# A change to a kernel

A Trainium2 kernel in raw Bass. Each change is traced through the code before it is run; then its result is given, and at the end why.

## The inputs

From the reference program:

~~~python
kernel_name = 'mk_perceiver_d1_seqx_r4_75b70d'
~~~

The reference program's inputs, by name, type and shape:

~~~text
x: float32 [2, 256, 512]
ctx_2048: float32 [2, 4096, 512]
mask_BxSx4224_bf0: bool [2, 256, 1056]
L0_xattn_wq: float32 [512, 512]
L0_xattn_wk: float32 [512, 512]
L0_xattn_wv: float32 [512, 512]
L0_xattn_wo: float32 [512, 512]
L0_attn_wq: float32 [512, 512]
L0_attn_wk: float32 [512, 512]
L0_attn_wv: float32 [512, 512]
L0_attn_wo: float32 [512, 512]
L0_attn_fq1_w: float32 [32, 32]
L0_attn_fq1_b: float32 [32]
L0_attn_fq2_w: float32 [32, 32]
L0_attn_fq2_b: float32 [32]
L0_attn_fk1_w: float32 [32, 32]
L0_attn_fk1_b: float32 [32]
L0_attn_fk2_w: float32 [32, 32]
L0_attn_fk2_b: float32 [32]
L0_attn_norm_w: float32 [32]
L0_ffn_w_gate: float32 [2048, 512]
L0_ffn_w_up: float32 [2048, 512]
L0_ffn_w_down: float32 [512, 2048]
~~~

## The kernel

This version passes the check below. Parts that the changes do not touch are left out, as marked.

~~~python
import concourse.bass as bass
from concourse import mybir
from contextlib import ExitStack
import numpy as np
B, L, D = 2, 256, 512
KV = 4096
HEADS, DK = 16, 32
FF = 2048
P = 128
QT = L // P
T4 = B * QT
DC = D // P
CH = 512
KT = CH // P
# ... lines 15 to 17 left out
LN_EPS = 1e-5
Q_EPS = 1e-5
RMS_EPS = 1e-5
XSCALE = float(D) ** -0.5
LSCALE = float(DK) ** -0.5
# ... lines 23 to 28 stand in the diff
                    w_gate, w_up, w_down, out):
    fp32 = mybir.dt.float32
    f32r = mybir.dt.float32r
    bf16 = mybir.dt.bfloat16
# ... lines 33 to 43 left out
    with es:
        def sb(name, shape, dt):
            return es.enter_context(nc.sbuf_tensor(name, shape, dt))
        def sem(name):
            return es.enter_context(nc.semaphore(name))
# ... lines 49 to 51 left out
        def raw(ap):
            return ap.bitcast(fp32)
        Q_SLOT, KN_SLOT, VN_SLOT, HT_SLOT, W0_SLOT, W1_SLOT = range(6)
        qT = slot(Q_SLOT)
        knT = slot(KN_SLOT)
        vn = slot(VN_SLOT)
        hT = slot(HT_SLOT)
        w0 = slot(W0_SLOT)
        w1 = slot(W1_SLOT)
        kT = slot(HT_SLOT)
        vbuf = [slot(KN_SLOT), slot(VN_SLOT)]
        pT = [w0[0][:, :, 0:256], w0[1][:, :, 0:256]]
        x_sb = sb("x_sb", [P, T4, D], fp32)
        stage = sb("stage", [P, 2, KT, D], fp32)
        wst = sb("wst", [P, 4, 4 * D], fp32)
        acc = sb("acc", [P, T4, D], fp32)
# ... lines 68 to 78 stand in the diff
        mv = sb("mv", [P, T4, 2], fp32)
        vare = sb("vare", [P, T4], fp32)
        rstd = sb("rstd", [P, T4], fp32)
        mhalf = sb("mhalf", [P, T4], fp32)
        nmc = sb("nmc", [P, QT], fp32)
        nmax = sb("nmax", [P, B, 2, QT], fp32)
        mbias = sb("mbias", [P, QT], fp32)
        mdiff = sb("mdiff", [P, 2, QT], fp32)
        alpha = sb("alpha", [P, 2, QT], fp32)
        rsum = sb("rsum", [P, 2, QT], fp32)
        lsum = sb("lsum", [P, B, QT], fp32)
        lres = sb("lres", [P, B, QT], fp32)
        asum = sb("asum", [P, UNITS], fp32)
        wmean = sb("wmean", [P, 3], fp32)
        wtot = sb("wtot", [P, 3], fp32)
        thr = sb("thr", [P, 2, 3], fp32)
# ... lines 95 to 100 stand in the diff
        amax = sb("amax", [P, T4], fp32)
        qsc = sb("qsc", [P, T4], fp32)
        rsc = sb("rsc", [P, T4], fp32)
        zmax = sb("zmax", [P, 4, T4], fp32)
        ps = es.enter_context(nc.psum_tensor("ps", [P, 8, 512], fp32))
        half = [ps[:, 0:4, :], ps[:, 4:8, :]]
        S = ps[:, 4:6, :]
        PV = ps[:, 6:8, :]
        TPb = ps[:, 0:2, :].rearrange("p a (k q) -> p (a k) q", q=256)
        def bank16(n):
            return ps[:, n:n + 2, :].rearrange("p a n -> p (a n)").bitcast(bf16)
        consts_loaded = sem("consts_loaded")
        x_loaded = [sem(f"x_loaded{n}") for n in range(T4)]
        small_loaded = sem("small_loaded")
        w_loaded = [sem(f"w_loaded{n}") for n in range(4)]
# ... lines 116 to 124 left out
        full = sem("full")
        hi_done = sem("hi_done")
        lo_done = sem("lo_done")
# ... lines 128 to 153 left out
        acc_done = sem("acc_done")
        lrec = sem("lrec")
        a_norm = sem("a_norm")
        x_upd = sem("x_upd")
# ... lines 158 to 169 stand in the diff
        ls_lo = sem("ls_lo")
        lo_full = sem("lo_full")
        o_copied = sem("o_copied")
        o_sq = sem("o_sq")
        ss_full = sem("ss_full")
        o_root = sem("o_root")
        o_rec = sem("o_rec")
        o_norm = sem("o_norm")
        o_hi = sem("o_hi")
        o_lo = sem("o_lo")
        q_amax = sem("q_amax")
# ... lines 181 to 207 left out
        XSRC = [wst[:, n, :].rearrange("p (t d) -> p t d", t=4) for n in range(4)]
        h_sb = acc
        T, PA, PB, PX, U = "transpose", "product, transposed", "product", "product into x", "unit"
        R1 = [(T, XSRC[0], None, w0),
              (T, h_sb, None, hT),
              (T, XSRC[1], None, w1),
              (PA, w0, hT, qT),
              (T, XSRC[2], None, w0),
              (PA, w1, hT, knT),
              (PB, hT, w0, vn),
              (T, XSRC[3], None, w1)]
        R2 = [(T, XSRC[0], None, qT),
              (U, 10, None, None),
              (T, acc, None, kT),
              (T, XSRC[1], None, knT),
              (T, XSRC[2], None, w0),
              (PX, kT, w1, None),
              (U, 11, None, None),
# ... lines 226 to 240 stand in the diff
            return sum(1 if r[0] == U else 4 for r in ROUNDS[:n])
        def splits_before(n):
            return sum(4 for r in ROUNDS[:n] if r[0] in (T, PA, PB))
        def xupds_before(n):
            return sum(4 for r in ROUNDS[:n] if r[0] == PX)
        def banks_free(pe, n, m):
            if n >= 2:
                kind, unit = ROUNDS[n - 2][:2]
                if kind == U:
                    pe.wait_ge(ffn_ev, unit + 1)
                elif kind == PX:
                    pe.wait_ge(x_upd, xupds_before(n - 2) + m + 1)
                else:
                    pe.wait_ge(lo_done, splits_before(n - 2) + m + 1)
        def split(pe, n):
            pe.wait_ge(lo_done, splits_before(n + 1))
        def round_pe(pe, n, tile_ready=None):
            kind, a, b, _ = ROUNDS[n]
            dst = half[n % 2]
            if kind == U:
                banks_free(pe, n, 3)
                for blk in range(16):
                    last = nc.tensor.transpose(bank16(4 * (n % 2))[:, blk * P:(blk + 1) * P],
                                               tern[:, a % 2, blk * P:(blk + 1) * P], identb[:, :])
                last.then_inc(full, 1)
            elif kind == T and tile_ready is not None:
                done, before = tile_ready
                for t in range(T4):
                    pe.wait_ge(done, before + t + 1)
                    for c in range(DC):
                        if t == 0:
                            banks_free(pe, n, c)
                        last = nc.tensor.transpose(dst[:, c, t * P:(t + 1) * P], a[:, t, c * P:(c + 1) * P], ident)
                        if t == T4 - 1:
                            last.then_inc(full, 1)
            elif kind == T:
                for c in range(DC):
                    banks_free(pe, n, c)
                    for t in range(4):
                        last = nc.tensor.transpose(dst[:, c, t * P:(t + 1) * P], a[:, t, c * P:(c + 1) * P],
                                                   ident)
                    last.then_inc(full, 1)
            else:
                for m in range(4):
                    banks_free(pe, n, m)
                    for c in range(DC):
                        for j, (u, v) in enumerate(((0, 0), (0, 1), (1, 0))):
                            last = nc.tensor.matmul(dst[:, m, :], a[u][:, c, m * P:(m + 1) * P], b[v][:, c, :],
                                                    start=(c == 0 and j == 0), stop=(c == DC - 1 and j == 2))
                    last.then_inc(full, 1)
        def round_act(act, n):
            kind, a, _, dst = ROUNDS[n]
            if kind == PX:
                return
            if kind == U:
                act.wait_ge(full, fulls_before(n) + 1)
                nc.scalar.activation(wt8[:, a, :], bank16(4 * (n % 2)), ACT.Copy, saturate=False).then_inc(ffn_ev, 1)
                return
            for m in range(4):
                act.wait_ge(full, fulls_before(n) + m + 1)
                nc.scalar.copy(dst[0][:, m, :], half[n % 2][:, m, :]).then_inc(hi_done, 1)
        def round_dve(dve, n):
            kind, _, _, dst = ROUNDS[n]
            if kind in (U, PX):
                return
            for m in range(4):
                dve.wait_ge(hi_done, splits_before(n) + m + 1)
                nc.vector.tensor_tensor(dst[1][:, m, :], half[n % 2][:, m, :], raw(dst[0][:, m, :]), ALU.subtract)\
                    .then_inc(lo_done, 1)
# ... lines 310 to 313 left out
        def layer_norm(dve, which, n=None, done=None):
            def normalise(t):
                dve.wait_ge(ln_rs, T4 * which + t + 1)
                nc.vector.tensor_scalar(h_sb[:, t, :], x_sb[:, t, :], mv[:, t, 0:1], rstd[:, t:t + 1],
                                        ALU.subtract, ALU.mult).then_inc(h_ready, 1)
            for t in range(T4):
                if which == 0:
                    dve.wait_ge(x_loaded[t], 16)
                else:
                    dve.wait_ge(full, fulls_before(n) + t + 1)
                    nc.vector.tensor_tensor(x_sb[:, t, :], x_sb[:, t, :], half[n % 2][:, t, :], ALU.add).then_inc(x_upd, 1)
                    dve.wait_ge(x_upd, T4 * (which - 1) + t + 1)
                nc.vector.bn_stats(bn[:, t, :], x_sb[:, t, :]).then_inc(ln_bn, 1)
                dve.wait_ge(ln_bn, T4 * which + t + 1)
                nc.vector.bn_aggr(mv[:, t, :], bn[:, t, :]).then_inc(ln_mv, 1)
                dve.wait_ge(ln_mv, T4 * which + t + 1)
                nc.vector.tensor_scalar(vare[:, t:t + 1], mv[:, t, 1:2], LN_EPS, None, ALU.add).then_inc(ln_ve, 1)
                if t:
                    normalise(t - 1)
            normalise(T4 - 1)
# ... lines 334 to 349 left out
        def butterfly(eng, t, s, lo, hi, done):
            w = 8 >> s
            src, dst = ((Y0[t % 2], Y1), (Y1, Y0[t % 2]))[s % 2]
            src = src.rearrange("p (a two w n) -> p a two w n", two=2, w=w, n=P)[:, :, :, :, lo:hi]
            dst = dst.rearrange("p (a two w n) -> p a two w n", two=2, w=w, n=P)[:, :, :, :, lo:hi]
            eng.tensor_tensor(dst[:, :, 0, :, :], src[:, :, 0, :, :], src[:, :, 1, :, :], ALU.add).then_inc(done, 1)
            eng.tensor_tensor(dst[:, :, 1, :, :], src[:, :, 0, :, :], src[:, :, 1, :, :], ALU.subtract).then_inc(done, 1)
        @block.sync
        def _(sp):
            for t in range(T4):
                sp.dma_start(x_sb[:, t, :], x_v[:, t, :]).then_inc(x_loaded[t], 16)
            for n, w in enumerate((xwq, xwk, xwv, xwo)):
                sp.dma_start(XSRC[n], w.rearrange("(t p) d -> p t d", p=P)).then_inc(w_loaded[n], 16)
                if n == 0:
                    sp.dma_start(cst[:, :], consts).then_inc(consts_loaded, 16)
# ... lines 365 to 370 left out
            def load_unit(j):
                if j < 4:
                    sp.wait_ge(full, fulls_before((1, 3, 5, 8)[j]))
                else:
                    sp.wait_ge(ffn_tern, j - 3)
                sp.dma_start(wst[:, j % 4, :].rearrange("p (t h) -> p t h", h=unit_v[j].shape[2]), unit_v[j])\
                    .then_inc(w_loaded[j % 4], 16)
# ... lines 378 to 387 left out
            for n, w in enumerate((awq, awk, awv, awo)):
                sp.wait_ge(ffn_tern, 9 + n)
                sp.dma_start(XSRC[n], w.rearrange("(t p) d -> p t d", p=P)).then_inc(w_loaded[n], 16)
# ... lines 391 to 395 left out
        def _(pool):
            nc.gpsimd.memset(fwn[:, :, :], 0.0).then_inc(pool_init, 1)
# ... lines 398 to 401 left out
            for f, (w, bias) in enumerate(((fq1_w, fq1_b), (fq2_w, fq2_b), (fk1_w, fk1_b), (fk2_w, fk2_b))):
                for m in range(4):
                    pool.dma_start(fwn[32 * m:32 * m + 32, f, 32 * m:32 * m + 32], w).then_inc(small_loaded, 16)
                    pool.dma_start(fb[32 * m:32 * m + 32, f:f + 1], bias.rearrange("(p a) -> p a", a=1))\
                        .then_inc(small_loaded, 16)
            for m in range(4):
                pool.dma_start(nwc[32 * m:32 * m + 32, :], norm_w.rearrange("(p a) -> p a", a=1)).then_inc(small_loaded, 16)
            def value_low(k, par):
                pool.wait_ge(v_hi, k + 1)
                nc.gpsimd.tensor_tensor(vbuf[par][1], stage[:, par, :, :], raw(vbuf[par][0]), ALU.subtract)\
                    .then_inc(v_lo, 1)
            with pool.Fori(0, B * CPB // 2) as i:
# ... lines 414 to 419 stand in the diff
                    if s == 0:
                        pool.wait_ge(y_copied, t + 1)
                    if 4 * t + s:
                        pool.wait_ge(bfly_p, 2 * (4 * t + s))
                    butterfly(nc.gpsimd, t, s, VCOLS, P, bfly_p)
        @block.tensor
        def _(pe):
            pe.wait_ge(consts_loaded, 16)
            for n in range(N1):
                if n in (0, 2, 4, 7):
                    pe.wait_ge(w_loaded[(0, 2, 4, 7).index(n)], 16)
                if n in (3, 5, 6):
                    split(pe, {3: 1, 5: 2, 6: 4}[n])
                round_pe(pe, n, tile_ready=(h_ready, 0) if n == 1 else None)
            PASS = ((0, 0), (0, 1), (1, 0))
# ... lines 435 to 478 left out
            def totals(n):
                pe.wait_ge(pool_init, 3)
                pe.wait_ge(ffn_abs, 4 * (n + 1))
                nc.tensor.matmul(ps[:, 4, 0:UNITS], ones[:, :], asum[:, :], start=True, stop=True).then_inc(ffn_tot, 1)
# ... lines 483 to 527 left out
            step(1, 15, 1, last_chunk=True, unit=9)
            pe.wait_ge(pT_lo, NSTEP)
            pe.wait_ge(acc_done, NSTEP - 1)
            pe.wait_ge(v_lo, B * CPB)
            weigh(vbuf[1], KT, 0)
# ... lines 533 to 602 stand in the diff
                    last = nc.tensor.transpose(bank16(0)[:, c * 512 + t * P:c * 512 + (t + 1) * P],
                                               hq[:, t, c * P:(c + 1) * P], identb[:, :])
            last.then_inc(hqT_full, 1)
            pe.wait_ge(diag_ready, T4)
            for t in range(T4):
                last = nc.tensor.matmul(ps[:, 2, t * P:(t + 1) * P], ones[:, :], probs[:, 1, t * P:(t + 1) * P],
# ... lines 609 to 647 left out
        def _(act):
            for n in range(N1):
                round_act(act, n)
            def magnitudes(j, place, loaded, spare=0):
                act.wait_ge(w_loaded[place], loaded)
# ... lines 653 to 658 left out
            def value_high(k, par, load, waited):
                act.wait_ge(ctx_loaded[par], load)
                act.wait_ge(pv_done, waited)
                nc.scalar.copy(vbuf[par][0], stage[:, par, :, :]).then_inc(v_hi, 1)
            def softmax(g, par, n):
                act.wait_ge(bias_ready, g + 1)
                for q in range(QT):
                    last = nc.scalar.activation(probs[:, q, 0:n], S[:, q, 0:n], ACT.Exp, bias=mbias[:, q:q + 1],
                                                scale=XSCALE, accum_out=rsum[:, par, q:q + 1])
                last.then_inc(probs_ready, 1)
                act.wait_ge(diff_ready, g + 1)
                nc.scalar.activation(alpha[:, par, :], mdiff[:, par, :], ACT.Exp, scale=XSCALE).then_inc(alpha_ready, 1)
            def keys_high(k):
                act.wait_ge(kT_full, k + 1)
                for s in range(2):
                    nc.scalar.copy(kT[0][:, 2 * s:2 * s + 2, :], half[0][:, 2 * s:2 * s + 2, :]).then_inc(kT_hi, 1)
            def probs_high(g, kts):
                act.wait_ge(pT_full, g + 1)
                nc.scalar.copy(pT[0][:, 0:kts, :], TPb[:, 0:kts, :]).then_inc(pT_hi, 1)
# ... lines 678 to 713 left out
            step(11, 1, 96, 12, unit=6, mags=(10, 2, 64))
            step(12, 0, 112, 13, unit=7, mags=(11, 3, 64))
            step(13, 1, 112, 14)
            step(14, 0, 128, 15, unit=8)
# ... lines 718 to 758 stand in the diff
            act.wait_ge(rb_full, 1)
            nc.scalar.copy(rb, ps[:, 2, :]).then_inc(rb_done, 1)
            for i in range(FC):
                act.wait_ge(g_scaled, i + 1)
                nc.scalar.activation(stage[:, 1, i % 4, :], gsc[:, i % 4, :], ACT.Silu).then_inc(g_act, 1)
            def transform_in(t):
# ... lines 765 to 769 left out
                nc.scalar.copy(Y0[t % 2], half[0].rearrange("p a n -> p (a n)")).then_inc(y_copied, 1)
            transform_in(0)
            for t in range(T4):
# ... lines 773 to 780 left out
                nc.scalar.copy(zT, bank16(4).rearrange("p (i n) -> p i n", i=FC)).then_inc(zT_done, 1)
        @block.vector
        def _(dve):
# ... lines 784 to 786 left out
            nc.vector.tensor_copy(identb[:, :], ident).then_inc(inits, 1)
# ... lines 788 to 791 left out
            nc.vector.memset(epsc[:, :], RMS_EPS).then_inc(inits, 1)
            nc.vector.memset(rndc[:, :], ROUND).then_inc(inits, 1)
            dve.wait_ge(full, fulls_before(2))
            nc.vector.memset(acc[:, :, :], 0.0).then_inc(inits, 1)
            dve.wait_ge(inits, 7)
            def thresholds(n):
# ... lines 798 to 801 left out
                nc.vector.tensor_scalar(wmean[:, :], wtot[:, :], 1.0 / (FF * D), Q_EPS, ALU.mult, ALU.max).then_inc(ffn_mean, 1)
                dve.wait_ge(ffn_mean, n + 1)
                nc.vector.tensor_scalar(thr[:, 0, :], wmean[:, :], 0.5, None, ALU.mult).then_inc(ffn_thr, 1)
                nc.vector.tensor_scalar(thr[:, 1, :], wmean[:, :], -0.5, None, ALU.mult).then_inc(ffn_thr, 1)
# ... lines 806 to 817 left out
            def running_max(b, g, par, old, n):
# ... lines 819 to 823 left out
                nc.vector.tensor_scalar(mbias[:, :], nmax[:, b, par, :], XSCALE, None, ALU.mult).then_inc(bias_ready, 1)
# ... lines 825 to 832 left out
            def accumulate(b, g, par):
                dve.wait_ge(alpha_ready, g + 1)
                nc.vector.tensor_tensor(lsum[:, b, :], lsum[:, b, :], alpha[:, par, :], ALU.mult).then_inc(lscaled, 1)
                dve.wait_ge(lscaled, 2 * g + 1)
                nc.vector.tensor_tensor(lsum[:, b, :], lsum[:, b, :], rsum[:, par, :], ALU.add).then_inc(lscaled, 1)
# ... lines 838 to 857 left out
            def normalise(b):
                nc.vector.reciprocal(lres[:, b, :], lsum[:, b, :]).then_inc(lrec, 1)
# ... lines 860 to 878 left out
            def running_max_(b, g, par, old, n):
# ... lines 880 to 884 left out
                nc.vector.tensor_scalar(mbias[:, :], nmax[:, b, par, :], XSCALE, None, ALU.mult).then_inc(bias_ready, 1)
# ... lines 886 to 900 left out
            normalise(0)
            step(1, 14, 0, unit=(8, 2, 0, 0))
            step(1, 15, 1, more=False, unit=(9, 2, 1, 1))
            ternary(10, 2, 2, 0)
# ... lines 905 to 953 stand in the diff
            nc.vector.tensor_scalar(rsc[:, :], amax[:, :], Q_EPS, 1.0 / QB, ALU.max, ALU.mult).then_inc(q_clip, 1)
            dve.wait_ge(q_clip, 1)
            nc.vector.reciprocal(qsc[:, :], rsc[:, :]).then_inc(q_rec, 1)
            dve.wait_ge(q_rec, 1)
            for t in range(T4):
                nc.vector.tensor_scalar(h_sb[:, t, :], h_sb[:, t, :], qsc[:, t:t + 1], ROUND, ALU.mult, ALU.add).then_inc(q_rnd, 1)
            for t in range(T4):
                dve.wait_ge(q_rnd, t + 1)
                nc.vector.tensor_scalar(hq[:, t, :], h_sb[:, t, :], ROUND, QB - 1, ALU.subtract, ALU.min).then_inc(hq_ready, 1)
            for t in range(T4):
                nc.vector.tensor_scalar(probs[:, 1, t * P:(t + 1) * P], ident, rsc[:, t:t + 1], wmean[:, 0:1], ALU.mult,
                                        ALU.mult).then_inc(diag_ready, 1)
            dve.wait_ge(rb_done, 1)
            for i in range(FC + 1):
                if i < FC:
# ... lines 969 to 971 left out
                    nc.vector.tensor_tensor(gsc[:, i % 4, :], ps[:, 2 * (i % 4), :], rb, ALU.mult).then_inc(g_scaled, 1)
# ... lines 973 to 977 left out
            nc.vector.tensor_scalar(zmax[:, 3, :], rsc[:, :], wmean[:, 1:2], float(FF) ** -0.5, ALU.mult, ALU.mult).then_inc(z_t, 1)
            dve.wait_ge(z_t, 1)
            def finish(t):
                dve.wait_ge(dn_full, t + 1)
                nc.vector.scalar_tensor_tensor(out=x_sb[:, t, :], in0=ps[:, 6 + t % 2, :], scalar=zmax[:, 1, t:t + 1],
                                               in1=x_sb[:, t, :], op0=ALU.mult, op1=ALU.add).then_inc(y_out, 1)
            for t in range(T4):
# ... lines 985 to 997 left out
                nc.vector.reciprocal(zmax[:, 2, t:t + 1], zmax[:, 1, t:t + 1]).then_inc(z_amax, 1)
# ... lines 999 to 1001 left out
                nc.vector.tensor_scalar(zmax[:, 1, t:t + 1], zmax[:, 1, t:t + 1], wmean[:, 2:3], 1.0 / QB, ALU.mult, ALU.mult)\
# ... lines 1003 to 1008 left out
                nc.vector.tensor_scalar(zq, Y0[t % 2], ROUND, QB - 1, ALU.subtract, ALU.min).then_inc(z_ready, 1)
            finish(T4 - 1)
_INS = ["x", "ctx_2048", "L0_xattn_wq", "L0_xattn_wk", "L0_xattn_wv", "L0_xattn_wo",
        "L0_attn_wq", "L0_attn_wk", "L0_attn_wv", "L0_attn_wo", "L0_attn_fq1_w", "L0_attn_fq1_b", "L0_attn_fq2_w",
        "L0_attn_fq2_b", "L0_attn_fk1_w", "L0_attn_fk1_b", "L0_attn_fk2_w", "L0_attn_fk2_b", "L0_attn_norm_w",
        "L0_ffn_w_gate", "L0_ffn_w_up", "L0_ffn_w_down"]
def constants():
    n = np.arange(P)
# ... lines 1017 to 1026 stand in the diff
    nc = bacc.Bacc("TRN2", target_bir_lowering=False, num_devices=1)
    arrays, args = {}, []
    given = [(n, np.ascontiguousarray(inputs[n])) for n in _INS]
    given.insert(2, ("consts", constants()))
    for name, a in given:
        arrays[f"in_{name}"] = a
        args.append(nc.dram_tensor(f"in_{name}", a.shape, mybir.dt.from_np(a.dtype), kind="ExternalInput").ap())
    o = nc.dram_tensor("out_x", (B, L, D), mybir.dt.float32, kind="ExternalOutput").ap()
# ... lines 1035 to 1037 left out
~~~

## The check

Each version is built for the chip and then run in the instruction-level simulator with its race detector on. The run must end, and the outputs must be finite and agree with the reference within bounds. A version can fail by a data race, a semaphore race, a deadlock, NaN or inf, wrong values, a read of memory that it has not written, or a refusal by the build. The simulator fills memory that was never written with NaN and refuses most reads of bytes that still belong to an earlier tile.

## Change 1, to the kernel above

~~~diff
--- before.py
+++ after.py
@@ -23,6 +23,7 @@
 QB = 128.0
 ROUND = 12582912.0
 LOWEST = -3.0e38
+CW = 7 * P + 2 * HEADS - DC
 UNITS = 12
 def perceiver_layer(nc, x, ctx, consts, xwq, xwk, xwv, xwo, awq, awk, awv, awo,
                     fq1_w, fq1_b, fq2_w, fq2_b, fk1_w, fk1_b, fk2_w, fk2_b, norm_w,
@@ -68,11 +69,12 @@
         probs = sb("probs", [P, QT, CH], fp32)
         wt8 = sb("wt8", [P, UNITS, 4 * D], fp8)
         tern = sb("tern", [P, 2, 4 * D], bf16)
-        cst = sb("cst", [P, 6 * P], fp32)
+        cst = sb("cst", [P, CW], fp32)
         ident = cst[:, 0:P]
         hada = cst[:, P:2 * P]
-        smask = cst[:, 2 * P:5 * P]
-        heads = cst[:, 5 * P:6 * P]
+        smask = cst[:, 2 * P:3 * P]
+        spread = cst[0:HEADS, 3 * P:7 * P]
+        gather = cst[:, 7 * P:CW]
         identb = sb("identb", [P, P], bf16)
         ones = sb("ones", [P, P], fp32)
         bn = sb("bn", [P, T4, 6], fp32)
@@ -95,6 +97,7 @@
         epsc = sb("epsc", [P, 1], fp32)
         rndc = sb("rndc", [P, 1], fp32)
         fb = sb("fb", [P, 4], fp32)
+        fbs = sb("fbs", [P, 1], fp32)
         nwc = sb("nwc", [P, 1], fp32)
         fwn = sb("fwn", [P, 4, P], fp32)
         fwT = sb("fwT", [P, 2, 4, P], f32r)
@@ -158,12 +161,21 @@
         fw_full = sem("fw_full")
         fw_hi = sem("fw_hi")
         fw_lo = sem("fw_lo")
-        f1_full = sem("f1_full")
-        f2_full = sem("f2_full")
-        f1_done = sem("f1_done")
-        f_prod = sem("f_prod")
-        f_hi = sem("f_hi")
-        f_lo = sem("f_lo")
+        fq_full = sem("fq_full")
+        fk_full = sem("fk_full")
+        fq_bias = sem("fq_bias")
+        fk_bias = sem("fk_bias")
+        q_prod = sem("q_prod")
+        k_prod = sem("k_prod")
+        qm_zero = sem("qm_zero")
+        qm_hi = sem("qm_hi")
+        qm_lo = sem("qm_lo")
+        k_hi = sem("k_hi")
+        k_lo = sem("k_lo")
+        bias_scaled = sem("bias_scaled")
+        table = sem("table")
+        bc_full = sem("bc_full")
+        ls_off = sem("ls_off")
         ls_full = sem("ls_full")
         ls_mask = sem("ls_mask")
         ls_hi = sem("ls_hi")
@@ -226,15 +238,24 @@
               (T, h_sb, None, hT),
               (PB, hT, w0, vn),
               (PA, qT, hT, w0),
-              (PA, knT, hT, w1),
-              (T, XSRC[3], None, knT)]
-        R3 = [(PX, qT, knT, None)]
+              (PA, knT, hT, w1)]
+        R3 = [(T, XSRC[3], None, w0),
+              (PX, None, w0, None)]
         Q1T, K1T, V1 = w0, w1, vn
-        smT = [[p[:, :, 0:3 * P] for p in w] for w in (w0, w1)]
+        K2T = w1
+        Qm = qT
+        smT = [[p[:, 0:3, :] for p in w] for w in (knT, hT)]
+        BLOCKS = ((0, 0), (1, 1), (0, 1))
+        f1q, f1k, prodQ, prodK = (stage[:, 0, r, :].rearrange("p (a n) -> p a n", a=2) for r in range(4))
+        masked = stage[:, 1, :, :].rearrange("p (a b) n -> p a b n", a=2)
         osq = wst[:, 0, :].rearrange("p (e n) -> p e n", e=4)
-        ort = wst[:, 1, :].rearrange("p (e n) -> p e n", e=4)
-        orc = wst[:, 2, :].rearrange("p (e n) -> p e n", e=4)
-        Q2T, K2T = qT, hT
+        ort = wst[0:HEADS, 1, 0:B * L].rearrange("p (b n) -> p b n", b=B)
+        orr = wst[0:HEADS, 1, B * L:2 * B * L].rearrange("p (b n) -> p b n", b=B)
+        onorm = wst[:, 2, :].rearrange("p (e n) -> p e n", e=4)
+        def o_part(b, h, v):
+            if b == 0:
+                return (knT, hT)[h][v][:, 3, :].rearrange("p (e n) -> p e n", e=2)
+            return qT[v][:, 2 * h:2 * h + 2, 0:L]
         ROUNDS = R1 + R2 + R3
         N1, N2 = len(R1), len(R1) + len(R2)
         def fulls_before(n):
@@ -414,6 +435,35 @@
                 for s in range(2):
                     value_low(2 * i + s, s)
             inverse_root(pool, 1)
+            pool.wait_ge(full, fulls_before(N2 - 1))
+            for v in range(2):
+                nc.gpsimd.memset(raw(Qm[v]), 0.0).then_inc(qm_zero, 1)
+            pool.wait_ge(qm_zero, 2)
+            def maps_split(u):
+                b, e = u // 4, u % 4
+                cols = slice(b * L, (b + 1) * L)
+                pool.wait_ge(k_prod, u + 1)
+                nc.gpsimd.tensor_copy(K2T[0][:, e, cols], prodK[:, u % 2, :]).then_inc(k_hi, 1)
+                pool.wait_ge(k_hi, u + 1)
+                nc.gpsimd.tensor_tensor(K2T[1][:, e, cols], prodK[:, u % 2, :], raw(K2T[0][:, e, cols]), ALU.subtract)\
+                    .then_inc(k_lo, 1)
+                pool.wait_ge(qm_hi, u + 1)
+                pool.wait_ge(k_lo, u + 1)
+                for m in range(4):
+                    rows = slice(32 * m, 32 * m + 32)
+                    place = slice(u % 2 * L, (u % 2 + 1) * L)
+                    nc.gpsimd.tensor_tensor(Qm[1][rows, m, place], prodQ[rows, u % 2, :], raw(Qm[0][rows, m, place]),
+                                            ALU.subtract).then_inc(qm_lo, 1)
+                    pool.wait_ge(qm_lo, 4 * u + m + 1)
+            maps_split(0)
+            maps_split(1)
+            for u in range(7):
+                if u < 6:
+                    maps_split(u + 2)
+                b, e = u // 4, u % 4
+                pool.wait_ge(o_copied, u + 1)
+                nc.gpsimd.tensor_tensor(osq[:, e, b * L:(b + 1) * L], acc[:, e, b * L:(b + 1) * L],
+                                        acc[:, e, b * L:(b + 1) * L], ALU.mult).then_inc(o_sq, 1)
             inverse_root(pool, 2)
             for t in range(T4):
                 for s in range(4):
@@ -533,70 +583,123 @@
             pe.wait_ge(ffn_ev, 10)
             for n in range(N1, N2):
                 kind, r = ROUNDS[n][0], n - N1
-                if r in (0, 3, 4, 11):
-                    pe.wait_ge(w_loaded[(0, 3, 4, 11).index(r)], 16 * 5)
+                if r in (0, 3, 4):
+                    pe.wait_ge(w_loaded[(0, 3, 4).index(r)], 16 * 5)
                 if kind == U:
                     pe.wait_ge(ffn_tern, ROUNDS[n][1] + 1)
                 if r in (5, 8):
                     split(pe, N1 + {5: 2, 8: 7}[r])
+                if r == 8:
+                    pe.wait_ge(fw_lo, 1)
                 round_pe(pe, n, tile_ready={2: (a_norm, 0), 7: (h_ready, T4)}.get(r))
-            pe.wait_ge(small_loaded, 16 * 36)
-            split(pe, N2 - 2)
-            for f in range(4):
-                last = nc.tensor.transpose(ps[:, 0, f * P:(f + 1) * P], fwn[:, f, :], ident)
-            last.then_inc(fw_full, 1)
-            pe.wait_ge(fw_lo, 1)
-            split(pe, N2 - 1)
-            for s, src in enumerate((Q1T, K1T)):
-                if s:
-                    pe.wait_ge(f_prod, 4)
-                for e in range(4):
+                if r == 6:
+                    pe.wait_ge(small_loaded, 16 * 36)
+                    for f in range(4):
+                        last = nc.tensor.transpose(ps[:, 2, f * P:(f + 1) * P], fwn[:, f, :], ident)
+                    last.then_inc(fw_full, 1)
+            def feature_maps(u):
+                b, e = u // 4, u % 4
+                for s, (src, ready, done) in enumerate(((Q1T, q_prod, fq_full), (K1T, k_prod, fk_full))):
+                    if u:
+                        pe.wait_ge(ready, u)
+                    elif s:
+                        split(pe, N2 - 1)
+                    else:
+                        split(pe, N2 - 2)
                     for f in range(2):
-                        for j, (u, v) in enumerate(PASS):
-                            last = nc.tensor.matmul(ps[:, 4 * f + e, :], fwT[:, u, 2 * s + f, :], src[v][:, e, :],
-                                                    start=(j == 0), stop=(j == 2))
-                        last.then_inc((f1_full, f2_full)[f], 1)
-            pe.wait_ge(f_lo, 2)
-            pe.wait_ge(f_prod, 8)
+                        for j, (p, q) in enumerate(PASS):
+                            last = nc.tensor.matmul(ps[:, 6 + s, f * L:(f + 1) * L], fwT[:, p, 2 * s + f, :],
+                                                    src[q][:, e, b * L:(b + 1) * L], start=(j == 0), stop=(j == 2))
+                    last.then_inc(done, 1)
             def lin_scores(u):
-                e, b = u // 2, u % 2
-                if u >= 1:
+                b, e = u // 4, u % 4
+                pe.wait_ge(k_lo, u + 1)
+                pe.wait_ge(qm_lo, 4 * u + 4)
+                if u:
                     pe.wait_ge(ls_mask, u)
-                for m in range(4):
-                    rows = slice(32 * m, 32 * m + 32)
-                    for t in range(2):
-                        for j, (p, q) in enumerate(PASS):
-                            last = nc.tensor.matmul(ps[:, m, 256 * t:256 + 128 * t],
-                                                    K2T[p][rows, e, b * L + t * P:b * L + (t + 1) * P],
-                                                    Q2T[q][rows, e, b * L + t * P:(b + 1) * L],
-                                                    start=(j == 0), stop=(j == 2), tile_position=(32 * m, 0))
+                    pe.wait_ge(ls_lo, 2 * u - 1)
+                for n, (kt, qt) in enumerate(BLOCKS):
+                    for j, (p, q) in enumerate(PASS):
+                        last = nc.tensor.matmul(ps[:, n, :], K2T[p][:, e, b * L + kt * P:b * L + (kt + 1) * P],
+                                                Qm[q][:, :, u % 2 * L + qt * P:u % 2 * L + (qt + 1) * P],
+                                                start=(j == 0), stop=(j == 2))
                 last.then_inc(ls_full, 1)
             def lin_out(u):
-                e, b = u // 2, u % 2
-                pe.wait_ge(ls_lo, u + 1)
-                if u >= 2:
-                    pe.wait_ge(o_copied, u - 1)
+                b, e = u // 4, u % 4
+                pe.wait_ge(ls_lo, 2 * u + 2)
+                if u:
+                    pe.wait_ge(o_copied, u)
                 cols = slice(e * P, (e + 1) * P)
-                for m in range(4):
-                    dst = ps[:, 4 + 2 * (u % 2) + m // 2, (m % 2) * L:(m % 2 + 1) * L]
-                    for j, (p, q) in enumerate(PASS):
-                        nc.tensor.matmul(dst, V1[p][:, 2 * b, cols], smT[u % 2][q][:, m, 0:2 * P], start=(j == 0), stop=False)
-                    for j, (p, q) in enumerate(PASS):
-                        last = nc.tensor.matmul(dst[:, P:2 * P], V1[p][:, 2 * b + 1, cols], smT[u % 2][q][:, m, 2 * P:3 * P],
-                                                start=False, stop=(j == 2))
+                for bank, terms in ((4, ((0, 0),)), (5, ((0, 2), (1, 1)))):
+                    for i, (kt, n) in enumerate(terms):
+                        for j, (p, q) in enumerate(PASS):
+                            last = nc.tensor.matmul(ps[:, bank, :], V1[p][:, 2 * b + kt, cols], smT[u % 2][q][:, n, :],
+                                                    start=(i == 0 and j == 0), stop=(i == len(terms) - 1 and j == 2))
                 last.then_inc(lo_full, 1)
+            def sum_squares(u):
+                b, e = u // 4, u % 4
+                pe.wait_ge(o_sq, u + 1)
+                if u == 4:
+                    pe.wait_ge(o_norm, 2)
+                nc.tensor.matmul(ps[0:HEADS, 3, 0:L], gather[:, DC * (3 - e):DC * (3 - e) + HEADS],
+                                 osq[:, e, b * L:(b + 1) * L], start=(e == 0), stop=(e == 3)).then_inc(ss_full, 1)
+            def spread_root(b, h, bank):
+                pe.wait_ge(o_rec, b + 1)
+                for e in (2 * h, 2 * h + 1):
+                    last = nc.tensor.matmul(ps[:, bank, e % 2 * L:(e % 2 + 1) * L], spread[:, e * P:(e + 1) * P], orr[:, b, :],
+                                            start=True, stop=True)
+                last.then_inc(bc_full, 1)
+            def transpose_out_weight(h):
+                for c in (2 * h, 2 * h + 1):
+                    if h:
+                        pe.wait_ge(lo_done, splits_before(N2) + c - 1)
+                    for t in range(4):
+                        last = nc.tensor.transpose(ps[:, 6 + c % 2, t * P:(t + 1) * P], XSRC[3][:, t, c * P:(c + 1) * P], ident)
+                    last.then_inc(full, 1)
+            def out_product(m):
+                b, q0 = m // QT, m % QT * P
+                for c in range(DC):
+                    for j, (u, v) in enumerate(PASS):
+                        last = nc.tensor.matmul(ps[:, m, :], o_part(b, c // 2, u)[:, c % 2, q0:q0 + P], w0[v][:, c, :],
+                                                start=(c == 0 and j == 0), stop=(c == DC - 1 and j == 2))
+                last.then_inc(full, 1)
+            feature_maps(0)
+            feature_maps(1)
             lin_scores(0)
             for u in range(8):
+                if u < 6:
+                    feature_maps(u + 2)
+                if u == 6:
+                    pe.wait_ge(w_loaded[3], 16 * 5)
+                    pe.wait_ge(q_prod, 8)
+                    pe.wait_ge(k_prod, 8)
+                    transpose_out_weight(0)
+                if u == 7:
+                    transpose_out_weight(1)
+                    for v in (4, 5):
+                        sum_squares(v)
                 if u < 7:
                     lin_scores(u + 1)
+                if 1 <= u < 5:
+                    sum_squares(u - 1)
+                if u in (5, 6):
+                    if u == 6:
+                        pe.wait_ge(o_norm, 1)
+                    spread_root(0, u - 5, 3)
                 lin_out(u)
+            sum_squares(6)
             pe.wait_ge(ls_mask, 8)
-            for e in range(4):
-                pe.wait_ge(o_sq, e + 1)
-                nc.tensor.matmul(ps[:, e, :], heads, osq[:, e, :], start=True, stop=True).then_inc(ss_full, 1)
+            pe.wait_ge(ls_lo, 16)
+            pe.wait_ge(o_lo, 2)
+            split(pe, N2)
+            out_product(0)
+            sum_squares(7)
+            out_product(1)
+            for h in range(2):
+                spread_root(1, h, 6 + h)
             pe.wait_ge(o_lo, 4)
-            pe.wait_ge(o_copied, 8)
-            round_pe(pe, N2)
+            out_product(2)
+            out_product(3)
             pe.wait_ge(hq_ready, T4)
             for c in range(DC):
                 for t in range(T4):
@@ -718,41 +821,77 @@
             step(15, 1, 128, 16, more=False, unit=9)
             for n in range(N1, N2):
                 round_act(act, n)
-            act.wait_ge(fw_full, 1)
-            nc.scalar.copy(fwT[:, 0, :, :], ps[:, 0, :].rearrange("p (f n) -> p f n", f=4)).then_inc(fw_hi, 1)
-            for s in range(2):
-                dst = (Q2T, K2T)[s]
-                for e in range(4):
-                    act.wait_ge(f1_full, 4 * s + e + 1)
-                    if s:
-                        act.wait_ge(f_prod, e + 1)
-                    nc.scalar.activation(stage[:, 0, e, :], ps[:, e, :], ACT.Identity, bias=fb[:, 2 * s:2 * s + 1])\
-                        .then_inc(f1_done, 1)
-                act.wait_ge(f_prod, 4 * s + 4)
-                nc.scalar.copy(dst[0], stage[:, 1, :, :]).then_inc(f_hi, 1)
+                if ROUNDS[n][:2] == (U, 11):
+                    act.wait_ge(fw_full, 1)
+                    nc.scalar.copy(fwT[:, 0, :, :], ps[:, 2, :].rearrange("p (f n) -> p f n", f=4)).then_inc(fw_hi, 1)
+            def maps_bias(u):
+                for src, dst, bias, scale, given, used, done in (
+                        (6, f1q, fbs[:, 0:1], LSCALE, fq_full, q_prod, fq_bias), (7, f1k, fb[:, 2:3], 1.0, fk_full, k_prod, fk_bias)):
+                    act.wait_ge(given, u + 1)
+                    if u >= 2:
+                        act.wait_ge(used, u - 1)
+                    nc.scalar.activation(dst[:, u % 2, :], ps[:, src, 0:L], ACT.Identity, bias=bias, scale=scale)\
+                        .then_inc(done, 1)
+            def queries_high(u):
+                act.wait_ge(q_prod, u + 1)
+                if u >= 2:
+                    act.wait_ge(ls_full, u - 1)
+                for m in range(4):
+                    rows = slice(32 * m, 32 * m + 32)
+                    last = nc.scalar.copy(Qm[0][rows, m, u % 2 * L:(u % 2 + 1) * L], prodQ[rows, u % 2, :])
+                last.then_inc(qm_hi, 1)
+            def scores_high(u):
+                act.wait_ge(ls_full, u + 1)
+                if u >= 2:
+                    act.wait_ge(lo_full, u - 1)
+                nc.scalar.copy(smT[u % 2][0][:, 2, :], ps[:, 2, :]).then_inc(ls_off, 1)
+                act.wait_ge(ls_mask, u + 1)
+                nc.scalar.copy(smT[u % 2][0][:, 0:2, :], masked[:, u % 2, :, :]).then_inc(ls_hi, 1)
             def out_copy(u):
-                e, b = u // 2, u % 2
+                b, e = u // 4, u % 4
                 act.wait_ge(lo_full, u + 1)
                 for m in range(4):
                     rows = slice(32 * m, 32 * m + 32)
-                    last = nc.scalar.copy(acc[rows, e, b * L:(b + 1) * L],
-                                          ps[rows, 4 + 2 * (u % 2) + m // 2, (m % 2) * L:(m % 2 + 1) * L])
+                    last = nc.scalar.copy(acc[rows, e, b * L:(b + 1) * L].rearrange("p (a n) -> p a n", a=2),
+                                          ps[rows, 4:6, m * P:(m + 1) * P])
                 last.then_inc(o_copied, 1)
-                if b:
-                    act.wait_ge(o_copied, u + 1)
-                    nc.scalar.activation(osq[:, e, :], acc[:, e, :], ACT.Square).then_inc(o_sq, 1)
+            def root(b):
+                act.wait_ge(ss_full, 4 * b + 4)
+                nc.scalar.activation(ort[:, b, :], ps[0:HEADS, 3, 0:L], ACT.Sqrt, scale=1.0 / DK, bias=epsc[0:HEADS, 0:1])\
+                    .then_inc(o_root, 1)
+            def out_high(b, h):
+                act.wait_ge(o_norm, 2 * b + h + 1)
+                nc.scalar.copy(o_part(b, h, 0), onorm[:, 2 * h:2 * h + 2, b * L:(b + 1) * L]).then_inc(o_hi, 1)
+            nc.scalar.activation(ort[:, 1, 0:1], epsc[0:HEADS, 0:1], ACT.Sqrt).then_inc(table, 1)
+            act.wait_ge(table, 1)
+            act.wait_ge(bias_scaled, 1)
+            maps_bias(0)
+            act.wait_ge(qm_zero, 2)
+            queries_high(0)
+            maps_bias(1)
+            queries_high(1)
+            scores_high(0)
             for u in range(8):
-                act.wait_ge(ls_mask, u + 1)
-                nc.scalar.copy(smT[u % 2][0], stage[:, u % 2, :, 0:3 * P]).then_inc(ls_hi, 1)
-                if u:
-                    out_copy(u - 1)
-            out_copy(7)
-            for e in range(4):
-                act.wait_ge(ss_full, e + 1)
-                nc.scalar.activation(ort[:, e, :], ps[:, e, :], ACT.Sqrt, scale=1.0 / DK, bias=epsc[:, 0:1]).then_inc(o_root, 1)
-            for e in range(4):
-                act.wait_ge(o_norm, e + 1)
-                nc.scalar.copy(qT[0][:, e, :], orc[:, e, :]).then_inc(o_hi, 1)
+                if u < 6:
+                    maps_bias(u + 2)
+                    queries_high(u + 2)
+                if u >= 6:
+                    for c in (2 * u - 12, 2 * u - 11):
+                        act.wait_ge(full, fulls_before(N2) + c + 1)
+                        nc.scalar.copy(w0[0][:, c, :], ps[:, 6 + c % 2, :]).then_inc(hi_done, 1)
+                if u < 7:
+                    scores_high(u + 1)
+                if u == 4:
+                    root(0)
+                if u >= 6:
+                    out_high(0, u - 6)
+                out_copy(u)
+                if u == 7:
+                    act.wait_ge(o_copied, 8)
+                    nc.scalar.activation(osq[:, 3, L:2 * L], acc[:, 3, L:2 * L], ACT.Square).then_inc(o_sq, 1)
+            root(1)
+            for h in range(2):
+                out_high(1, h)
             act.wait_ge(hqT_full, 1)
             act.wait_ge(hq_ready, T4)
             nc.scalar.copy(hqT, bank16(0).rearrange("p (c n) -> p c n", c=DC)).then_inc(hqT_done, 1)
@@ -905,49 +1044,75 @@
             ternary(11, 2, 3, 1)
             accumulate(B - 1, NSTEP - 1, 1)
             normalise(1)
+            dve.wait_ge(small_loaded, 16 * 36)
+            nc.vector.tensor_scalar(fbs[:, :], fb[:, 0:1], LSCALE, None, ALU.mult).then_inc(bias_scaled, 1)
             for n in range(N1, N2):
                 round_dve(dve, n)
                 if ROUNDS[n][0] == PX:
                     layer_norm(dve, 1, n)
-            dve.wait_ge(fw_hi, 1)
-            nc.vector.tensor_tensor(fwT[:, 1, :, :], ps[:, 0, :].rearrange("p (f n) -> p f n", f=4), raw(fwT[:, 0, :, :]),
-                                    ALU.subtract).then_inc(fw_lo, 1)
-            for s in range(2):
-                dst = (Q2T, K2T)[s]
-                if s:
-                    dve.wait_ge(f_hi, 1)
-                for e in range(4):
-                    dve.wait_ge(f1_done, 4 * s + e + 1)
-                    dve.wait_ge(f2_full, 4 * s + e + 1)
-                    if s and e == 0:
-                        dve.wait_ge(f_lo, 1)
-                    nc.vector.scalar_tensor_tensor(out=stage[:, 1, e, :], in0=ps[:, 4 + e, :],
-                                                   scalar=fb[:, 2 * s + 1:2 * s + 2], in1=stage[:, 0, e, :],
-                                                   op0=ALU.add, op1=ALU.mult).then_inc(f_prod, 1)
-                dve.wait_ge(f_hi, s + 1)
-                nc.vector.tensor_tensor(dst[1], stage[:, 1, :, :], raw(dst[0]), ALU.subtract).then_inc(f_lo, 1)
-            dve.wait_ge(f_lo, 2)
+                    dve.wait_ge(fw_hi, 1)
+                    nc.vector.tensor_tensor(fwT[:, 1, :, :], ps[:, 2, :].rearrange("p (f n) -> p f n", f=4),
+                                            raw(fwT[:, 0, :, :]), ALU.subtract).then_inc(fw_lo, 1)
+            def maps_product(u):
+                for src, f1, bias, dst, given, used, parts, done in (
+                        (6, f1q, 1, prodQ, fq_bias, qm_lo, 4, q_prod), (7, f1k, 3, prodK, fk_bias, k_lo, 1, k_prod)):
+                    dve.wait_ge(given, u + 1)
+                    if u >= 2:
+                        dve.wait_ge(used, parts * (u - 1))
+                    nc.vector.scalar_tensor_tensor(out=dst[:, u % 2, :], in0=ps[:, src, L:2 * L], scalar=fb[:, bias:bias + 1],
+                                                   in1=f1[:, u % 2, :], op0=ALU.add, op1=ALU.mult).then_inc(done, 1)
+            def mask_scores(u):
+                dve.wait_ge(ls_full, u + 1)
+                nc.vector.tensor_tensor(masked[:, u % 2, :, :].rearrange("p a (m n) -> p (a m) n", n=P),
+                                        ps[:, 0:2, :].rearrange("p a (m n) -> p (a m) n", n=P),
+                                        smask.unsqueeze(1).to_broadcast([P, 8, P]), ALU.mult).then_inc(ls_mask, 1)
+            def scores_low(u):
+                dve.wait_ge(ls_off, u + 1)
+                nc.vector.tensor_tensor(smT[u % 2][1][:, 2, :], ps[:, 2, :], raw(smT[u % 2][0][:, 2, :]), ALU.subtract)\
+                    .then_inc(ls_lo, 1)
+                dve.wait_ge(ls_hi, u + 1)
+                nc.vector.tensor_tensor(smT[u % 2][1][:, 0:2, :], masked[:, u % 2, :, :], raw(smT[u % 2][0][:, 0:2, :]),
+                                        ALU.subtract).then_inc(ls_lo, 1)
+            def inverse(b):
+                dve.wait_ge(o_root, b + 1)
+                nc.vector.reciprocal(orr[:, b, :], ort[:, b, :]).then_inc(o_rec, 1)
+            def out_norm(b, h, bank):
+                dve.wait_ge(bc_full, 2 * b + h + 1)
+                nc.vector.scalar_tensor_tensor(out=onorm[:, 2 * h:2 * h + 2, b * L:(b + 1) * L],
+                                               in0=acc[:, 2 * h:2 * h + 2, b * L:(b + 1) * L], scalar=nwc[:, 0:1],
+                                               in1=ps[:, bank, :].rearrange("p (e n) -> p e n", e=2),
+                                               op0=ALU.mult, op1=ALU.mult).then_inc(o_norm, 1)
+            def out_low(b, h):
+                dve.wait_ge(o_hi, 2 * b + h + 1)
+                nc.vector.tensor_tensor(o_part(b, h, 1), onorm[:, 2 * h:2 * h + 2, b * L:(b + 1) * L], raw(o_part(b, h, 0)),
+                                        ALU.subtract).then_inc(o_lo, 1)
+            maps_product(0)
+            maps_product(1)
+            mask_scores(0)
+            scores_low(0)
             for u in range(8):
-                dve.wait_ge(ls_full, u + 1)
-                nc.vector.tensor_tensor(stage[:, u % 2, :, 0:3 * P], half[0][:, :, 0:3 * P],
-                                        smask.unsqueeze(1).to_broadcast([P, 4, 3 * P]), ALU.mult).then_inc(ls_mask, 1)
-                if u >= 2:
-                    dve.wait_ge(lo_full, u - 1)
-                dve.wait_ge(ls_hi, u + 1)
-                nc.vector.tensor_tensor(smT[u % 2][1], stage[:, u % 2, :, 0:3 * P], raw(smT[u % 2][0]), ALU.subtract)\
-                    .then_inc(ls_lo, 1)
-            for e in range(4):
-                dve.wait_ge(o_root, e + 1)
-                nc.vector.reciprocal(orc[:, e, :], ort[:, e, :]).then_inc(o_rec, 1)
-                dve.wait_ge(o_rec, e + 1)
-                nc.vector.scalar_tensor_tensor(out=orc[:, e, :], in0=acc[:, e, :], scalar=nwc[:, 0:1], in1=orc[:, e, :],
-                                               op0=ALU.mult, op1=ALU.mult).then_inc(o_norm, 1)
-                if e:
-                    dve.wait_ge(o_hi, e)
-                    nc.vector.tensor_tensor(qT[1][:, e - 1, :], orc[:, e - 1, :], raw(qT[0][:, e - 1, :]), ALU.subtract).then_inc(o_lo, 1)
-            dve.wait_ge(o_hi, 4)
-            nc.vector.tensor_tensor(qT[1][:, 3, :], orc[:, 3, :], raw(qT[0][:, 3, :]), ALU.subtract).then_inc(o_lo, 1)
-            layer_norm(dve, 2, N2)
+                if u < 6:
+                    maps_product(u + 2)
+                if u < 7:
+                    mask_scores(u + 1)
+                if u >= 6:
+                    for c in (2 * u - 12, 2 * u - 11):
+                        dve.wait_ge(hi_done, splits_before(N2) + c + 1)
+                        nc.vector.tensor_tensor(w0[1][:, c, :], ps[:, 6 + c % 2, :], raw(w0[0][:, c, :]), ALU.subtract)\
+                            .then_inc(lo_done, 1)
+                if u < 7:
+                    scores_low(u + 1)
+                if u == 4:
+                    inverse(0)
+                if u in (5, 6):
+                    out_norm(0, u - 5, 3)
+                if u >= 6:
+                    out_low(0, u - 6)
+            inverse(1)
+            for h in range(2):
+                out_norm(1, h, 6 + h)
+                out_low(1, h)
+            layer_norm(dve, 2, N2 + 1)
             dve.wait_ge(h_ready, 3 * T4)
             nc.vector.tensor_reduce(amax[:, :], h_sb[:, :, :], AX.X, ALU.max, apply_absolute_value=True).then_inc(q_amax, 1)
             dve.wait_ge(q_amax, 1)
@@ -1017,10 +1182,12 @@
     had = np.ones((1, 1), np.float32)
     while had.shape[0] < P:
         had = np.block([[had, had], [had, -had]])
-    causal = np.where(n[:, None] <= n[None, :], LSCALE, 0.0)
-    full = np.full((P, P), LSCALE)
-    head = (n[:, None] // DK == n[None, :] // DK).astype(np.float32)
-    return np.concatenate([np.eye(P), had, causal, full, causal, head], axis=1).astype(np.float32)
+    causal = n[:, None] <= n[None, :]
+    spread = np.zeros((P, DC * P))
+    spread[:HEADS] = np.arange(HEADS)[:, None] == (np.arange(DC)[:, None] * DC + n[None, :] // DK).reshape(1, -1)
+    gather = np.zeros((P, 2 * HEADS - DC))
+    gather[n, HEADS - DC + n // DK] = 1.0
+    return np.concatenate([np.eye(P), had, causal, spread, gather], axis=1).astype(np.float32)
 def kernel(**inputs):
     import concourse.bacc as bacc
     from concourse.bass_utils import run_bass_kernel_spmd as run
~~~

### Trace

1. Hunks in order.
- CW = 896 + 32 - 4 = 924; `cst` grows from 768 to 924 columns; `smask` shrinks; `spread` and `gather` are new; `fbs` is new.
- Semaphores: the f1/f2 set becomes fq/fk, `q_prod`, `qm_*`, `k_*`, `bias_scaled`, `table`, `bc_full` and `ls_off`.
- Rounds: R2 loses its last transpose and R3 becomes T(XSRC[3] to w0) plus PX, so N1=8, N2=19. Aliases: K2T=w1, Qm=qT, smT=knT/hT rows 0:3, pieces of `stage` and `wst`, `o_part`.
- Pool: Qm memsets, `maps_split`, and squares for u=0..6.
- PE: feature weight transposes into bank 2, feature maps in banks 6/7, scores in 0-2, output in 4/5, sums in 3, spread in 3 for b=0 and in 6/7 for b=1, `out_product`.
- ACT and DVE: matching stages; ACT takes the square for u=7.
- Host constants.

2. Constants. `gather[n, 12+n//32]=1`, sliced at 4*(3-e): output column is 4e+n//32, the head number. For e=0 the slice is 12:28 of 28, for e=3 it is 0:16. `spread[h, 128c+n]` is 1 where h = 4c+n//32. Both fit 924 columns. LSCALE leaves the mask and enters through `scale=LSCALE` with `fbs = fb*LSCALE` on one query factor, so the product carries it once. The tensors' own sizes grow by 624 bytes for `cst` plus 4 for `fbs`; the total cannot be formed from the printed lines.

3. Do the weight transposes in bank 2 at r=6 collide? Round 14 is U 11 in half[0]; `bank16(0)` covers banks 0 and 1. `banks_free(pe, 14, 3)` waits for round 12's last low split, so bank 2 is drained. ACT copies after `fw_full`, DVE subtracts after `fw_hi`, and round 16 waits `fw_lo >= 1` before writing bank 2. Round 15 does not depend on it: DVE finishes layer_norm before waiting for `fw_hi`. Closed.

4. Feature maps. u=0, s=0 waits `split(N2-2)`, covering round 17 (w0, and banks 4-7 drained); s=1 waits `split(N2-1)` for w1 and banks 0-3. For u=1, `q_prod >= 1` means DVE has read bank 6, and DVE waited `fq_bias` first, so ACT's read is over too. `f1q` reuse at u=2 waits `q_prod >= 1`; `prodQ` reuse waits `qm_lo >= 4`, `prodK` waits `k_lo >= 1`. K2T overwrites K1T in place, but only the columns (e,b) whose matmul finished, through `fk_full` then `k_prod`. Nothing is left open here.

5. Qm. Pool waits `full >= fulls_before(18)`, so round 17, the last reader of qT, is done; both memsets precede `qm_zero >= 2`, which ACT also awaits. At u=2 `queries_high` waits `ls_full >= 1`, so scores(0) has read columns 0:256. Pool's low part follows `qm_hi`. PE waits `qm_lo >= 4u+4` and `k_lo >= u+1`. Off-diagonal head blocks stay zero, so K=128 contraction gives one head's score per column block.

6. Scores. u=1 waits `ls_mask >= 1` (banks 0,1 read) and `ls_lo >= 1`, which is the bank-2 subtraction of u=0, itself after `ls_off`. ACT on bank 2 and DVE on banks 0,1 never share a bank. `mask_scores(2)` rewrites masked half 0 after `scores_low(0)`, which waited for ACT's `ls_hi`. smT reuse waits `lo_full >= u-1` on ACT, and DVE follows through `ls_off`. Shapes: [P,8,128] against [P,2,512] split by 128, equal.

7. Output. Bank 4 takes (kt 0, n 0); bank 5 takes (0,2) and (1,1), matching BLOCKS. u waits `o_copied >= u`; the copy takes rows 32m and columns 128m of both banks. `acc` is h_sb, whose transpose (round 15) is long done.

8. Is there a deadlock around u=5..7? At u=6 PE waits `q_prod`, `k_prod >= 8` (DVE did u+2=7 at u=5), transposes, scores(7), then `o_norm >= 1` (DVE at u=5, from `bc_full` 1). ACT at u=6 waits full for c=0,1, already issued. DVE `mask_scores(7)` waits `ls_full >= 8`, needing only mask 7 and low 13, both finished by u=5. At u=7 PE waits `lo_done` for c=0,1 (DVE u=6), then `o_sq >= 5` and 6, and `o_norm >= 2`. No cycle.

9. Who increments `o_sq`? Pool: `for u in range(7)` with `pool.wait_ge(o_copied, u + 1)` and the square into osq, giving increments 1..7. ACT: after `act.wait_ge(o_copied, 8)`, the `ACT.Square` with `.then_inc(o_sq, 1)`. PE then runs `sum_squares(6)` with `pe.wait_ge(o_sq, 7)`. Can ACT's increment be the seventh? Pool's u=6 square starts once o_copied is 7. ACT's square needs o_copied 8, from lin_out(7). PE before lin_out(7) waited only for `o_sq >= 6`, through `sum_squares(5)`. lin_out(7) needs `ls_lo >= 16` and `o_copied >= 7`, neither behind Pool's u=6 square. ACT's other u=7 waits are `full`, `o_norm >= 2` and `lo_full`; none follows that square either.
So nothing orders Pool's seventh increment before ACT's. The wait for 7 can be met by six from Pool plus ACT's one, and PE would then read osq[:,2,256:512] while Pool may still be writing it.

10. Does another line restore the order? `sum_squares(6)` stands after `lin_out(7)` on PE, with no other Pool semaphore waited between. `k_lo` and `qm_lo` counts end at maps_split(7), before the u=6 square (that call sits at Pool's u=5). Nothing closes it. The later wait for 8 is a full total and is sound; waits for 5 and 6 precede lin_out(7), hence ACT's increment.

11. Remaining places. Bank 3: root(0) reads at ss_full 4, spread_root waits `o_rec`, sum_squares(4) waits `o_norm >= 2`; `out_product(3)` comes after `o_lo >= 4`, past root(1). w0 is rewritten after feature_maps(7) on PE. Out weights for banks 6/7 are drained by `split(N2)` before spread_root(1). o_part for b=1 overwrites Qm columns 0:256 after all scores. GpSimd touches no PSUM; each DVE op takes one PSUM tensor, as the Trainium skill's PSUM page requires.

12. Weighing: arithmetic, bank use and liveness trace through. The one open place is `o_sq`, with two incrementing engines and an intermediate threshold. On ordinary timing Pool's square would probably finish first, giving right values, but a detector looking at ordering should object to the wait for 7. The same fault also shows as an unordered read of osq; the semaphore is met first. Forecast: a semaphore race.

Verdict before the run: it fails with a semaphore race (chance of passing: 20 in 100).

### Result

The version failed with a semaphore race.

~~~text
SemaphoreRace: Activation (I-3630) increments semaphore 177:o_sq from 7 to 8 and is not ordered after PE (I-2602)'s wait for it >= 7, which can be met by Pool (I-350) (incremented it to 7) and also by this update: on hardware the wait may pass after either.
~~~

## Trying a fix

Step 9 found this: PE (I-2602) is the `o_sq` wait for 7 in `sum_squares(6)`, Pool (I-350) the square counted to 7, and Activation (I-3630) the `ACT.Square` raising 7 to 8. Activation's increment has to follow Pool's seventh.

~~~diff
--- before.py
+++ after.py
@@ -889,4 +889,5 @@
                 if u == 7:
                     act.wait_ge(o_copied, 8)
+                    act.wait_ge(o_sq, 7)
                     nc.scalar.activation(osq[:, 3, L:2 * L], acc[:, 3, L:2 * L], ACT.Square).then_inc(o_sq, 1)
             root(1)
~~~

With `act.wait_ge(o_sq, 7)`, Activation's increment follows all seven that PE counts, so the wait for 7 can be met by Pool alone and `osq` is complete. Pool's last square needs only `o_copied` at 7, which Activation raised at u=6, so no cycle arises. No memory or semaphore is added. The remaining risk is a second fault that stopping at this race hid. Chance of passing: 87 in 100.

The patched version passed the check.

The pass bears out that ordering Activation's increment behind Pool's seven settles `o_sq`; the patched version was not run on a chip. It cures the fault. It gives up the overlap of Activation's last square with Pool's u=6 square; `root(1)` already waited for all eight squares, through `ss_full` at 8. Moving `sum_squares(6)` ahead of `lin_out(7)`, on which Activation's square depends, would also do by the code; no run tested that.

## Why change 1 failed

A wait for at least a count speaks for the increments that it counts only if every other increment that could stand in for one of them is ordered after the wait or after those that it counts. The message reports that the first order is missing, and by step 9 the second is missing too; the patch makes the second. Before the change ACT alone raised `o_sq`, in its own program order.

A chip could be harmed. By the code, PE could read `osq[:, 2, L:2 * L]` while Pool still writes it; the Trainium skill's architecture page says engines run in parallel and synchronise only through semaphores. That late-Pool schedule is not run.

The trace in hindsight. The forecast was right. Steps 9 and 10 decided it, and both hold: the first found the wait for 7 open, the second rightly cleared the waits for 5, 6 and 8. Step 8 falls short in one place: `lin_scores(7)` needs not only mask 7 and low 13 but also `k_lo` 8 and `qm_lo` 32, which Pool's `maps_split(7)` gives without closing a cycle, so its conclusion stands. Step 11's last sentence is loose: the limit is at most one PSUM tensor input, and the second subtraction in `scores_low` takes none. The result confirms the race itself; the other closings gain support from the patched version, which passed the check with one wait added.

To carry over. When more than one engine raises a semaphore, as after a change that moves some of several like operations, check each intermediate wait: could an increment that it does not count, ordered neither after the wait nor after the counted ones, stand in for one that it means?
